# A change to a kernel

A Trainium2 kernel in raw Bass. Each change is traced through the code before it is run; then its result is given, and at the end why.

## The inputs

The reference program's inputs, by name, type and shape:

~~~text
x: float32 [12500, 64]
src: int32 [212500]
dst: int32 [212500]
edge_attr_64: float32 [212500, 64]
L0_gnn_W: float32 [64, 128]
L0_gnn_attn_l: float32 [2, 64]
L0_gnn_attn_r: float32 [2, 64]
L0_gnn_bn_gamma: float32 [64]
L0_gnn_bn_beta: float32 [64]
L1_gnn_W1: float32 [64, 64]
L1_gnn_a1s: float32 [64]
L1_gnn_a1d: float32 [64]
L1_gnn_b1: float32 [64]
L1_gnn_W2: float32 [64, 64]
L1_gnn_a2s: float32 [64]
L1_gnn_a2d: float32 [64]
L1_gnn_b2: float32 [64]
L1_gnn_W3: float32 [64, 64]
L1_gnn_a3s: float32 [64]
L1_gnn_a3d: float32 [64]
L1_gnn_b3: float32 [64]
~~~

## The kernel

This version passes the check below. Parts that the changes do not touch are left out, as marked.

~~~python
from contextlib import ExitStack
import concourse.bass as bass
from concourse import mybir
F32 = mybir.dt.float32
I32 = mybir.dt.int32
BF16 = mybir.dt.bfloat16
ALU = mybir.AluOpType
ACT = mybir.ActivationFunctionType
AX = mybir.AxisListType
P = 128
D = 64
ROWS = 125
NB = P
CUTS = 5
Q = 16
CAP = P * Q
GROUP = 4
BANK = 512
CHUNKS = -(-Q // GROUP)
RING = 4
# ... lines 21 to 23 left out
ROW = D + 3
INTS = 4
FLOATS = 2
def bcast(ap, axis, count):
    wide = ap.unsqueeze(axis)
    shape = list(wide.shape)
    shape[axis] = count
    return wide.to_broadcast(shape)
# ... lines 32 to 35 left out
        def sb(name, shape, dt=F32):
            return ctx.enter_context(nc.sbuf_tensor(name, shape, dt))
# ... lines 38 to 57 left out
def own_steps(eng, chain, base=0):
    count = {}
    def step(ins, signal=None):
        signal, before = (chain, base) if signal is None else (signal, 0)
        count[id(signal)] = count.get(id(signal), 0) + 1
        ins.then_inc(signal, 1)
        eng.wait_ge(signal, before + count[id(signal)])
    step.taken = lambda: count[id(chain)]
    return step
def list_units(nc, con, dst, unit_ints, unit_floats, n_nodes, n_edges, make_nodes):
    groups = -(-n_edges // CAP)
    blocks = -(-n_nodes // NB)
    rows = ROWS
    row_len = n_edges // rows
    per_part = unit_ints.shape[0] // P
    SUMS = 5
    assert rows * row_len == n_edges and dst.shape[0] >= groups * CAP
    assert SUMS * (per_part + 1) <= BANK and blocks <= groups <= P and groups < 256
    with ExitStack() as ctx:
        def sb(name, shape, dt=F32):
            return ctx.enter_context(nc.sbuf_tensor(name, shape, dt))
# ... lines 79 to 81 left out
        dst_rows = sb("dst_rows", [rows, row_len], I32)
        dst_after = sb("dst_after", [rows, 1], I32)
        dst_first = sb("dst_first", [groups, 1], I32)
        dst_next = sb("dst_next", [groups, 1], I32)
        dst_f = sb("dst_f", [rows, row_len])
        after_f = sb("after_f", [rows, 1])
        falls = sb("falls", [rows, row_len])
        fallen = sb("fallen", [rows, 1])
# ... lines 90 to 125 left out
        with nc.Block() as block:
            @block.sync
            def _(sp):
                def rows_from(off):
                    return dst[off:off + n_edges].rearrange("(p j) -> p j", p=rows)
# ... lines 131 to 175 left out
            def _(ve):
# ... lines 177 to 185 left out
                def find_spans():
# ... lines 187 to 191 left out
                    step(ve.tensor_scalar(all_units[:, :], group_id[:, :], float(blocks), float(groups),
                                          ALU.is_lt, ALU.mult))
                def count_units():
                    ve.wait_ge(falls_summed, 1)
                    step(ve.tensor_scalar(is_sorted[:, :], ps_falls[:, 0:1], 0.0, None, ALU.is_equal))
                    step(ve.tensor_scalar(unsorted[:, :], is_sorted[:, :], -1.0, 1.0, ALU.mult, ALU.add))
                    step(ve.tensor_scalar(steps[:, 2:3], span[:, :], is_sorted[0:groups, 0:1], None, ALU.mult))
# ... lines 199 to 202 left out
                    step(ve.scalar_tensor_tensor(steps[:, 1:2], units_extra[:, :], is_sorted[0:groups, 0:1],
                                                 all_units[:, :], ALU.mult, ALU.add), units_known)
# ... lines 205 to 213 left out
                def write_list():
# ... lines 215 to 219 left out
                    step(ve.scalar_tensor_tensor(node_step[:, :], rnd[:, :], is_sorted[:, 0:1], sums[:, :, 0],
                                                 ALU.mult, ALU.add))
                    step(ve.scalar_tensor_tensor(edge_step[:, :], rnd[:, :], unsorted[:, 0:1], sums[:, :, 0],
                                                 ALU.mult, ALU.add))
                    step(ve.scalar_tensor_tensor(node0[:, :], node_step[:, :], float(NB), sums[:, :, 2],
                                                 ALU.mult, ALU.add))
# ... lines 226 to 228 left out
                    step(ve.tensor_scalar(edge_step[:, :], edge_step[:, :], float(CAP), float((groups - 1) * CAP),
                                          ALU.mult, ALU.min))
# ... lines 231 to 260 left out
            def _(te):
                te.wait_ge(falls_counted, 1)
                te.matmul(ps_falls[:, 0:1], con.ones[0:rows, :], fallen[:, :]).then_inc(falls_summed, 1)
# ... lines 264 to 269 left out
                for c in range(per_part + 1):
                    ins = te.matmul(ps_sums[:, SUMS * c:SUMS * (c + 1)],
                                    past[0:groups - 1, c:c + (P - 1) * per_part + 1:per_part],
                                    steps_split[0:groups - 1, :])
                ins.then_inc(units_summed, 1)
# ... lines 275 to 277 left out
class LayerNorm:
    def __init__(self, ve, nodes):
        self.ve, self.n, self.step = ve, nodes, own_steps(ve, nodes.chain)
# ... lines 281 to 283 left out
    def centre(self, c):
        ve, n = self.ve, self.n
# ... lines 286 to 289 left out
        self.step(ve.scalar_tensor_tensor(x, bcast(mean, 2, D), -1.0 / D, x, ALU.mult, ALU.add), n.centred)
    def sum(self, c):
        ve, n = self.ve, self.n
# ... lines 293 to 295 left out
    def scale(self, c):
        ve, n = self.ve, self.n
# ... lines 298 to 301 left out
        self.step(ve.tensor_tensor(x, x, bcast(rstd, 2, D), ALU.mult), n.scaled)
class FirstNodes:
    def __init__(self, nc, con, ctx, x, attn_l, attn_r, w, table, heads):
        def sb(name, shape, dt=F32):
            return ctx.enter_context(nc.sbuf_tensor(name, shape, dt))
# ... lines 307 to 309 left out
        self.con, self.x, self.attn, self.w, self.table, self.heads = con, x, (attn_l, attn_r), w, table, heads
# ... lines 311 to 354 left out
    def extend(self, ve):
        step = own_steps(ve, self.w_made)
        ve.wait_ge(self.w_loaded, 64)
        step(ve.tensor_tensor(self.wp[:, :, :], self.wp[:, :, :], bcast(self.ws[:, :], 1, 2), ALU.mult))
# ... lines 359 to 405 left out
    def tensor(self, te, first, last):
        if first == 0:
            te.wait_ge(self.w_made, 5)
        for g in range(first, last):
            if g < self.groups:
# ... lines 411 to 414 left out
                for j in range(GROUP // 2):
                    b = g * GROUP + 2 * j
                    ins = te.transpose(self.ps_t[g % 2][:, j * ROWS:(j + 1) * ROWS],
                                       self.xs[:, b:b + 2, :].rearrange("p t d -> p (t d)"),
                                       self.con.ident[0:ROWS, 0:ROWS])
                ins.then_inc(self.turned, 1)
            if g >= 1:
# ... lines 422 to 424 left out
                for j in range(GROUP // 2):
                    at = 2 * j * self.width
                    ins = te.matmul(self.ps_o[(g - 1) % 2][0:ROWS, at:at + 2 * self.width],
                                    self.h_t[(g - 1) % 2][:, j * ROWS:(j + 1) * ROWS], self.pair_w[:, :])
                ins.then_inc(self.multiplied, 1)
# ... lines 430 to 436 left out
def make_extended(ve, step, ext):
    wx, a_s, a_d, wp = ext
    for k, a in enumerate((a_s, a_d)):
        step(ve.tensor_tensor(wp[:, :], wx[:, 0:D], a[:, :], ALU.mult))
        step(ve.tensor_reduce(wx[:, D + k:D + k + 1], wp[:, :], AX.X, ALU.add))
class MiddleNodes:
    def __init__(self, nc, con, ctx, x, gamma, beta, w, a_src, a_dst):
        def sb(name, shape, dt=F32):
            return ctx.enter_context(nc.sbuf_tensor(name, shape, dt))
# ... lines 446 to 469 left out
    def run(self, h_rows, x_rows, table):
# ... lines 471 to 483 left out
        with ExitStack() as ctx:
            def sb(name, shape, dt=F32):
                return ctx.enter_context(nc.sbuf_tensor(name, shape, dt))
# ... lines 487 to 509 left out
            with nc.Block() as block:
# ... lines 511 to 524 left out
                def _(ve):
                    step = own_steps(ve, chain)
                    def spread_out(c):
                        tile = hs[:, self.cols(c), :]
                        step(ve.tensor_tensor(tile, tile, bcast(node_mean[:, :], 1, nb // chunks), ALU.subtract),
                             spread)
                    def to_unit(c):
                        tile = hs[:, self.cols(c), :]
                        step(ve.tensor_tensor(tile, tile, bcast(root[:, :], 1, nb // chunks), ALU.mult))
                    def residual(c):
                        tile, x = hs[:, self.cols(c), :], xs[:, self.cols(c), :]
                        step(ve.tensor_tensor(tile, tile, bcast(self.bt[:, :], 1, nb // chunks), ALU.add))
# ... lines 537 to 539 left out
                    def centre(c):
                        x = xs[:, self.cols(c), :]
                        step(ve.tensor_reduce(mean[:, self.cols(c)], x, AX.X, ALU.add))
                        step(ve.scalar_tensor_tensor(hs[:, self.cols(c), :], bcast(mean[:, self.cols(c)], 2, D),
                                                     -1.0 / D, x, ALU.mult, ALU.add), centred)
# ... lines 545 to 552 left out
                    for k, a in enumerate((self.a_s, self.a_d)):
                        extend(ve.tensor_tensor(wp[:, :], self.wx[:, 0:D], a[:, :], ALU.mult))
# ... lines 555 to 560 left out
                    step(ve.tensor_scalar(node_mean[:, :], node_mean[:, :], 1.0 / self.n_nodes, None, ALU.mult))
# ... lines 562 to 567 left out
                    step(ve.tensor_tensor(root[:, :], root[:, :], self.gm[:, :], ALU.mult))
# ... lines 569 to 580 left out
                def _(ac):
                    def square(c, rows, ready, done):
                        ac.wait_ge(ready, c + 1)
                        ac.activation(sq[:, self.cols(c), :], rows[:, self.cols(c), :], ACT.Square).then_inc(done, 1)
# ... lines 585 to 594 left out
                    def scale_products(g):
# ... lines 596 to 598 left out
                        for j in range(GROUP):
                            b = g * GROUP + j
                            ins = ac.activation(rows_out[:, b, 1:ROW], ps_o[g % 2][0:ROWS, j * width:(j + 1) * width],
                                                ACT.Copy, scale=rstd[:, b:b + 1])
                        ins.then_inc(products_scaled, 1)
# ... lines 604 to 622 left out
                def _(te):
                    def sum_blocks(out, rows, cols, start, stop):
                        return te.matmul(out[0:ROWS, 0:(cols.stop - cols.start) * D], con.ones[0:ROWS, 0:ROWS],
                                         rows[:, cols, :].rearrange("p b d -> p (b d)"), start=start, stop=stop)
                    for c in range(chunks):
                        te.wait_ge(h_loaded[c], 16)
                        for cols in wide(self.cols(c).start, self.cols(c).stop):
                            ins = sum_blocks(ps_mean, hs, cols, cols.start == 0, cols.stop == nb)
                    ins.then_inc(summed, 1)
                    for c in range(chunks):
                        te.wait_ge(squared, c + 1)
                        for cols in wide(self.cols(c).start, self.cols(c).stop):
                            ins = sum_blocks(ps_var, sq, cols, cols.start == 0, cols.stop == nb)
                    ins.then_inc(var_summed, 1)
                    te.wait_ge(w_made, 7)
                    for g in range(groups + 1):
                        if g < groups:
# ... lines 640 to 643 left out
                            for j in range(GROUP // 2):
                                b = g * GROUP + 2 * j
                                ins = te.transpose(ps_t[g % 2][:, j * ROWS:(j + 1) * ROWS],
                                                   hs[:, b:b + 2, :].rearrange("p t d -> p (t d)"),
                                                   con.ident[0:ROWS, 0:ROWS])
                            ins.then_inc(turned, 1)
                        if g >= 1:
# ... lines 651 to 653 left out
                            for j in range(GROUP // 2):
                                at = 2 * j * width
                                ins = te.matmul(ps_o[(g - 1) % 2][0:ROWS, at:at + 2 * width],
                                                h_t[(g - 1) % 2][:, j * ROWS:(j + 1) * ROWS], pair_w[:, :])
                            ins.then_inc(multiplied, 1)
def heads_layer(nc, con, name, units, src, dst, table, out, middle, edge_attr, attn_l, w_out):
    unit_ints, unit_floats = units
    heads = 2
    row = D + 2 * heads
    part = D + 1
    vals = 2 * heads
    PARTS = 3
    PAIRS = Q // 2
    TURN_BANKS = 2
    IN_PSUM = GROUP
    HALVED = (Q - IN_PSUM) // 3
    IOTA_AT = P
    assert HALVED == IN_PSUM
    RESULT_AT, PROJ_AT, CARRY_AT = heads * part, heads * part + NB, heads * part + NB + D
    MAX_AT = BANK // 2
    MAX_IN_AT = Q * PARTS * vals
    assert CARRY_AT + heads * part <= BANK and MAX_IN_AT + heads <= MAX_AT
    with ExitStack() as ctx:
        def sb(tag, shape, dt=F32):
            return ctx.enter_context(nc.sbuf_tensor(f"{name}_{tag}", shape, dt))
        def ps(tag):
            return ctx.enter_context(nc.psum_tensor(f"{name}_{tag}", [P, BANK], F32))
        def sem(tag):
            return con.sem(f"{name}_{tag}")
        def ring(make, tag, *args):
            return [make(f"{tag}{k}", *args) for k in range(RING)]
        def after(h):
            return (h + 1) % RING
        def before(h, by=1):
            return (h - by) % RING
        unit_int = ring(sb, "unit_int", [1, INTS], I32)
        store_int = [sb(f"store_int{k}", [1, INTS], I32) for k in range(2)]
        unit_par = ring(sb, "unit_par", [P, FLOATS])
        idx = ring(sb, "idx", [P, Q], I32)
        dst_ids = ring(sb, "dst_ids", [P, Q], I32)
        rows_in = ring(sb, "rows_in", [P, Q, row])
        edges = ring(sb, "edges", [P, Q, D])
        own = ring(sb, "own", [NB, row])
        out_sb = ring(sb, "out_sb", [NB, D])
        dst_local = sb("dst_local", [P, Q])
        onehot = ring(sb, "onehot", [P, Q, NB])
        onehot_t = [sb(f"onehot_t{k}", [NB, CAP], BF16) for k in range(2)]
        mask = sb("mask", [P, Q, NB], BF16)
        masked = sb("masked", [P, heads, Q - IN_PSUM, NB])
        top = sb("top", [P, 2 * HALVED, NB])
        column_max = sb("column_max", [P, heads, NB])
        max_src = sb("max_src", [NB, heads])
        max_unit = sb("max_unit", [NB, heads])
        max_before = sb("max_before", [NB, heads])
        rescale = ring(sb, "rescale", [NB, heads])
        node_vals = sb("node_vals", [NB, vals])
        rest = sb("rest", [NB, vals])
# ... lines 711 to 717 stand in the diff
        inverse = sb("inverse", [NB, heads])
        result = sb("result", [NB, heads * D])
        result_t = sb("result_t", [heads * D, NB])
        pairs_t = sb("pairs_t", [P, PAIRS, P])
        edge_scores = sb("edge_scores", [P, Q, heads])
        scores_sum = sb("scores_sum", [P, Q, heads])
        w_cols = sb("w_cols", [P, heads * D])
        al = sb("al", [P, heads * D])
        wl = sb("wl", [P, heads])
        pair_w = sb("pair_w", [P, 2 * heads])
        w_heads = sb("w_heads", [P, D])
        ps_turn = [ps(f"ps_turn{g}") for g in range(TURN_BANKS)]
        ps_edge, ps_acc, ps_scores, ps_weights = ps("ps_edge"), ps("ps_acc"), ps("ps_scores"), ps("ps_weights")
        acc_ps, result_ps, proj_ps, carry_ps = (ps_acc[:, at:at + n] for at, n in (
            (0, heads * part), (RESULT_AT, NB), (PROJ_AT, D), (CARRY_AT, heads * part)))
        ps_masked = [ps(f"ps_masked{k}")[:, 0:IN_PSUM * NB].rearrange("p (t n) -> p t n", n=NB) for k in range(heads)]
        weights = ps_weights[:, 0:Q * heads].rearrange("p (t k) -> p t k", k=heads)
        iota = ps_weights[:, IOTA_AT:IOTA_AT + NB]
        carried_max = ps_edge[0:NB, MAX_IN_AT:MAX_IN_AT + heads]
        int_loaded, idx_loaded, meta_loaded, own_loaded, gathered, stored, edges_loaded = (
            ring(sem, tag) for tag in ("int_loaded", "idx_loaded", "meta_loaded", "own_loaded",
                                      "gathered", "stored", "edges_loaded"))
        rows_taken = ring(sem, "rows_taken")
        store_int_loaded = [sem(f"store_int_loaded{k}") for k in range(2)]
        w_loaded, w_made, state_set = sem("w_loaded"), sem("w_made"), sem("state_set")
        middle_loaded, x_loaded = sem("middle_loaded"), sem("x_loaded")
        chain = sem("chain")
        passed_sp, passed_gp, passed_te = sem("passed_sp"), sem("passed_gp"), sem("passed_te")
        local_made, onehot_built, turned, onehot_copied, mask_made, unit_used = (
            sem("local_made"), sem("onehot_built"), sem("turned"), sem("onehot_copied"), sem("mask_made"),
            sem("unit_used"))
        pairs_turned, pairs_copied, scored, scores_copied, scores_ready = (
            sem("pairs_turned"), sem("pairs_copied"), sem("scored"), sem("scores_copied"), sem("scores_ready"))
        masked_made, columns_maxed, maxima_turned = (
            sem("masked_made"), sem("columns_maxed"), sem("maxima_turned"))
        split_made, expanded, logits_made, weights_made, rescaled = (
            sem("split_made"), sem("expanded"), sem("logits_made"), sem("weights_made"), sem("rescaled"))
        rows_weighted, aggregated, acc_carried = sem("rows_weighted"), sem("aggregated"), sem("acc_carried")
        result_made, result_turned, result_copied, projected, out_made = (
            sem("result_made"), sem("result_turned"), sem("result_copied"), sem("projected"), sem("out_made"))
        def last_round(eng):
            last = eng.value_load(con.last_unit[0:1, 0:1], min_val=0, max_val=unit_ints.shape[0] - 2 * RING)
            return eng.snap(last // RING)
        def unit_rounds(eng):
            return eng.snap(last_round(eng) + 1)
        with nc.Block() as block:
            @block.sync
            def _(sp):
# ... lines 766 to 785 left out
                def load_edges(u, h, k, wait, node0, edge0):
# ... lines 787 to 793 left out
                    wait_used(rows_weighted, RING * k + h + 2 - RING, wait or h == RING - 1)
                    load_window(edges[h], edge_attr, edge0, edges_loaded[h])
# ... lines 796 to 798 left out
                def store(u, h, k):
# ... lines 800 to 802 left out
                    wait_apart(sp, stored[before(h)], 16 * k + 32 + 16 * (h > 0), passed_sp)
# ... lines 804 to 825 left out
                with sp.Fori(0, last) as i:
                    for h in range(RING):
                        n = sp.snap(RING * i + RING + h)
                        load_unit(n + RING, h, i + 2, True)
                        store(sp.snap(RING * i + RING - 2 + h), before(h, 2), sp.snap(i + 1) if h >= 2 else i)
# ... lines 831 to 855 left out
            def _(ve):
# ... lines 857 to 862 left out
                step(ve.tensor_tensor(al[:, :], al[:, :], w_cols[:, :], ALU.mult))
# ... lines 864 to 872 left out
                step(ve.memset(onehot[RING - 1][:, :, :], 0.0))
                step(ve.memset(edges[RING - 1][:, :, :], 0.0))
# ... lines 875 to 885 left out
                def build_onehot(n, h):
                    ve.wait_ge(local_made, n + 1)
                    ve.tensor_tensor(onehot[h][:, :, :], bcast(iota, 1, Q), bcast(dst_local[:, :], 2, NB),
                                     ALU.is_equal).then_inc(onehot_built, 1)
                def take_rows(i, h, n):
                    ve.wait_ge(gathered[h], 16 * Q * i + 16 * Q)
                    ve.wait_ge(scores_copied, n + 1)
                    ve.tensor_tensor(scores_sum[:, :, :], edge_scores[:, :, :], rows_in[h][:, :, D:D + heads],
                                     ALU.add).then_inc(scores_ready, 1)
                    ve.wait_ge(edges_loaded[h], 16 * i + 16)
                    ve.tensor_tensor(edges[h][:, :, :], edges[h][:, :, :], rows_in[h][:, :, 0:D], ALU.add
                                     ).then_inc(rows_taken[h], 1)
                def begin(i, h, step):
                    ve.wait_ge(own_loaded[h], 16 * i + 16)
                    step(ve.tensor_copy(node_vals[:, 0:heads], own[h][:, D + heads:row]))
                    ve.sem_inc(unit_used, 1)
                def head_max(n, hd, step):
                    ve.wait_ge(masked_made, 2 * heads * n + 2 * hd + 1)
                    low, middle_part, high = (slice(k * HALVED, (k + 1) * HALVED) for k in range(3))
                    step(ve.tensor_tensor(top[:, 0:HALVED, :], masked[:, hd, low, :], ps_masked[hd], ALU.max))
                    ve.wait_ge(masked_made, 2 * heads * n + 2 * hd + 2)
                    step(ve.tensor_tensor(top[:, HALVED:, :], masked[:, hd, middle_part, :], masked[:, hd, high, :],
                                          ALU.max))
                    step(ve.tensor_reduce(column_max[:, hd, :], top[:, :, :].rearrange("p t n -> p n t"), AX.X,
                                          ALU.max))
                    ve.sem_inc(columns_maxed, 1)
                def finish(n, step):
                    ve.wait_ge(acc_carried, heads * n + heads)
                    ve.wait_ge(aggregated, n + 2)
                    step(ve.tensor_tensor(acc[:, :], acc_in[:, :], acc_ps, ALU.add))
                    step(ve.tensor_scalar(inverse[:, :], acc[:, D::part], 1e-16, None, ALU.add))
                    step(ve.reciprocal(inverse[:, :], inverse[:, :]))
                    step(ve.tensor_scalar(result[:, 0:D], acc[:, 0:D], inverse[:, 0:1], None, ALU.mult))
                    ve.tensor_scalar(result[:, D:2 * D], acc[:, part:part + D], inverse[:, 1:2], None,
                                     ALU.mult).then_inc(result_made, 1)
                def node_maxima(n, h, step):
                    ve.wait_ge(maxima_turned, n + 1)
                    step(ve.tensor_reduce(max_src[:, :], ps_edge[0:NB, MAX_AT:MAX_AT + heads * P]
                                          .rearrange("p (h e) -> p h e", h=heads), AX.X, ALU.max))
                    step(ve.tensor_tensor(max_unit[:, :], node_vals[:, 0:heads], max_src[:, :], ALU.add))
                    step(ve.scalar_tensor_tensor(max_unit[:, :], max_unit[:, :], SLOPE, max_unit[:, :],
                                                 ALU.mult, ALU.max))
                    step(ve.tensor_tensor(node_vals[:, heads:vals], max_before[:, :], max_unit[:, :], ALU.max))
                    step(ve.tensor_copy(node_split[:, 0, :], node_vals[:, :]))
                    step(ve.tensor_tensor(rest[:, :], node_vals[:, :], node_split[:, 0, :], ALU.subtract))
                    step(ve.tensor_copy(node_split[:, 1, :], rest[:, :]))
                    ve.tensor_tensor(node_split[:, 2, :], rest[:, :], node_split[:, 1, :], ALU.subtract
                                     ).then_inc(split_made, 1)
                    step(ve.tensor_tensor(rescale[h][:, :], max_before[:, :], node_vals[:, heads:vals],
                                          ALU.subtract))
# ... lines 936 to 949 stand in the diff
                                          .rearrange("p (t s k) -> p t k s", s=PARTS, k=vals), AX.X, ALU.add))
                    step(ve.tensor_tensor(logits[:, :, :], scores_sum[:, :, :], edge_vals[:, :, 0:heads], ALU.add))
                    step(ve.scalar_tensor_tensor(logits[:, :, :], logits[:, :, :], SLOPE, logits[:, :, :],
                                                 ALU.mult, ALU.max))
                    step(ve.tensor_tensor(logits[:, :, :], logits[:, :, :], edge_vals[:, :, heads:vals],
                                          ALU.subtract))
                    ve.tensor_scalar(logits[:, :, :], logits[:, :, :], 0.0, None, ALU.min).then_inc(logits_made, 1)
                localize(0, 0)
                build_onehot(0, 0)
                with ve.Fori(0, rounds) as i:
                    for h in range(RING):
                        n = ve.snap(RING * i + h)
                        step = own_steps(ve, chain, ve.snap(n * STEPS))
                        take_rows(i, h, n)
                        begin(i, h, step)
                        localize(i + (h == RING - 1), after(h))
                        ve.wait_ge(weights_made, n + 1)
                        ve.wait_ge(aggregated, n + 1)
                        build_onehot(n + 1, after(h))
# ... lines 969 to 983 stand in the diff
                rounds = unit_rounds(ac)
                def copy_onehot(n, h, chunks):
                    for g in chunks:
                        cols = len(chunk_cols(g)) * P
                        ac.wait_ge(turned, CHUNKS * n + g + 1)
                        ac.activation(onehot_t[h % 2][:, g * BANK:g * BANK + cols],
                                      ps_turn[g % TURN_BANKS][0:NB, 0:cols], ACT.Copy).then_inc(onehot_copied, 1)
                def copy_pairs(n):
                    ac.wait_ge(pairs_turned, n + 1)
                    for j0 in range(0, PAIRS, GROUP):
                        j1 = min(j0 + GROUP, PAIRS)
                        ins = ac.activation(
                            pairs_t[:, j0:j1, :],
                            ps_turn[j0 // GROUP][:, 0:(j1 - j0) * P].rearrange("p (j e) -> p j e", e=P),
                            ACT.Copy)
                    ins.then_inc(pairs_copied, 1)
                def copy_scores(n):
                    ac.wait_ge(scored, n + 1)
                    ac.activation(edge_scores[:, :, :], ps_scores[:, 0:Q * heads]
                                  .rearrange("p (t k) -> p t k", k=heads), ACT.Copy
                                  ).then_inc(scores_copied, 1)
                def make_mask(n, h):
                    ac.wait_ge(onehot_built, n + 1)
                    ac.activation(mask[:, :, :], onehot[h][:, :, :], ACT.Copy, bias=-BIG, scale=BIG
                                  ).then_inc(mask_made, 1)
                def copy_result(n):
                    ac.wait_ge(result_turned, n + 1)
                    ac.activation(result_t[:, :], result_ps, ACT.Copy).then_inc(result_copied, 1)
                def carry_sums(n, h):
                    ac.wait_ge(rescaled, n + 1)
                    ac.wait_ge(result_turned, n + 1)
                    for hd in range(heads):
                        cols = slice(hd * part, (hd + 1) * part)
                        ac.activation(acc_in[:, cols], carry_ps[:, cols], ACT.Copy,
                                      scale=rescale[before(h)][:, hd:hd + 1]).then_inc(acc_carried, 1)
                def copy_out(i, h, n):
                    k = before(h, 2)
                    ac.wait_ge(projected, n + 1)
                    ac.wait_ge(stored[k], 16 * i + 16 + 16 * (h >= 2))
                    ac.activation(out_sb[k][:, :], proj_ps, ACT.Copy,
                                  scale=1.0 / heads).then_inc(out_made, 1)
                x_count = middle.load_x(ac, x_loaded)
                ac.sem_inc(weights_made, 1)
                ac.sem_inc(rescaled, 1)
                ac.sem_inc(acc_carried, 2)
                ac.sem_inc(out_made, 1)
                def make_masked(n, hd):
                    for t in range(Q):
                        tile = ps_masked[hd][:, t, :] if t < IN_PSUM else masked[:, hd, t - IN_PSUM, :]
                        ins = ac.activation(tile, mask[:, t, :], ACT.Identity, bias=scores_sum[:, t, hd:hd + 1])
                        if t % (2 * IN_PSUM) == 2 * IN_PSUM - 1:
                            ins.then_inc(masked_made, 1)
# ... lines 1036 to 1039 left out
                with ac.Fori(0, rounds) as i:
                    for h in range(RING):
# ... lines 1042 to 1056 left out
                        ac.activation(weights, logits[:, :, :], ACT.Exp).then_inc(weights_made, 1)
                        ac.activation(rescale[h][:, :], rescale[h][:, :], ACT.Exp).then_inc(rescaled, 1)
                for h in range(2):
                    n = ac.snap(RING * rounds + h)
                    if h == 0:
                        carry_sums(n, h)
                    copy_result(n)
                    copy_out(rounds, h, n)
                ac.wait_ge(x_loaded, x_count)
            @block.tensor
            def _(te):
                rounds = unit_rounds(te)
                def turn_pairs(n, k, h):
                    te.wait_ge(edges_loaded[h], 16 * k + 16)
                    if not isinstance(n, int) or n > 0:
                        te.wait_ge(onehot_copied, CHUNKS * n)
                    for j in range(PAIRS):
                        ins = te.transpose(ps_turn[j // GROUP][:, j % GROUP * P:(j % GROUP + 1) * P],
                                           edges[h][:, 2 * j:2 * j + 2, :].rearrange("p t d -> p (t d)"),
                                           con.ident[:, :])
                    ins.then_inc(pairs_turned, 1)
                def score_pairs(n):
                    te.wait_ge(pairs_copied, n + 1)
                    if not isinstance(n, int) or n > 0:
                        te.wait_ge(scores_copied, n)
                    for j in range(PAIRS):
                        at = 2 * heads * j
                        ins = te.matmul(ps_scores[:, at:at + 2 * heads], pairs_t[:, j, :], pair_w[:, :])
                    ins.then_inc(scored, 1)
                def turn_onehot(n, h, chunks):
                    te.wait_ge(onehot_built, n + 1)
                    te.wait_ge(pairs_copied, n + 1)
                    for g in chunks:
                        if g >= TURN_BANKS:
                            te.wait_ge(onehot_copied, CHUNKS * n + g - TURN_BANKS + 1)
                        for t in chunk_cols(g):
                            ins = te.transpose(ps_turn[g % TURN_BANKS][0:NB, t % GROUP * P:(t % GROUP + 1) * P],
                                               onehot[h][:, t, :], con.ident[:, :])
                        ins.then_inc(turned, 1)
                def turn_result(n, h):
                    te.wait_ge(out_made, n + 1)
                    wait_apart(te, result_made, n + 1, passed_te)
                    te.matmul(carry_ps, shift_mat[before(h)][:, :], acc[:, :])
                    te.transpose(result_ps, result[:, :], con.ident[0:NB, 0:NB]).then_inc(result_turned, 1)
                def project(n):
                    te.wait_ge(result_copied, n + 1)
                    te.matmul(proj_ps, result_t[:, :], w_heads[:, :]).then_inc(projected, 1)
                def aggregate(n, h):
# ... lines 1105 to 1111 stand in the diff
                te.wait_ge(w_made, 5)
                turn_pairs(0, 0, 0)
                turn_onehot(0, 0, range(CHUNKS))
                score_pairs(0)
                turn_pairs(1, 0, 1)
                with te.Fori(0, rounds) as i:
                    for h in range(RING):
                        n = te.snap(RING * i + h)
                        turn_onehot(n + 1, after(h), range(0, TURN_BANKS))
                        score_pairs(n + 1)
                        turn_onehot(n + 1, after(h), range(TURN_BANKS, CHUNKS))
                        te.wait_ge(columns_maxed, heads * n + heads)
                        for hd in range(heads):
                            ins = te.transpose(ps_edge[0:NB, MAX_AT + hd * P:MAX_AT + (hd + 1) * P],
                                               column_max[:, hd, :], con.ident[:, :])
                        ins.then_inc(maxima_turned, 1)
                        turn_result(n, h)
                        te.wait_ge(split_made, n + 1)
                        for t in range(Q):
                            te.matmul(ps_edge[:, PARTS * vals * t:PARTS * vals * (t + 1)],
                                      onehot_t[h % 2][:, t * P:(t + 1) * P],
                                      node_split[:, :, :].rearrange("p s k -> p (s k)"))
                        te.matmul(carried_max, shift_mat[after(h)][:, :], node_vals[:, heads:vals]
                                  ).then_inc(expanded, 1)
                        project(n)
                        turn_pairs(n + 2, i + (h >= 2), before(h, 2))
# ... lines 1138 to 1145 stand in the diff
    unit_ints, unit_floats = units
    part = D + 1
    src_at, dst_at = part, part + 1
    out_cols = D if residual is not None else ROW
    OFF = RING
    HALF, REST = Q // 2, 12
    THIRD = Q // 4
    STORES = 2 if residual is not None else 1
    N_OUT = out.shape[0]
    IOTA_AT, MROW_AT, MAX_AT, MAX_IN_AT = 0, P, 2 * P, 3 * P
    PROJ_AT, CARRY_AT = P, P
    with ExitStack() as ctx:
        def sb(tag, shape, dt=F32):
            return ctx.enter_context(nc.sbuf_tensor(f"{name}_{tag}", shape, dt))
        def ps(tag, banks=1):
            return ctx.enter_context(nc.psum_tensor(f"{name}_{tag}", [P, banks * BANK], F32))
        def sem(tag):
            return con.sem(f"{name}_{tag}")
        def ring(make, tag, *args):
            return [make(f"{tag}{k}", *args) for k in range(RING)]
        def two(make, tag, *args):
            return [make(f"{tag}{k}", *args) for k in range(2)]
        def after(h):
            return (h + 1) % RING
        def before(h, by=1):
            return (h - by) % RING
        unit_int = ring(sb, "unit_int", [1, INTS], I32)
        store_int = [sb(f"store_int{k}", [1, INTS], I32) for k in range(2)]
        unit_par = ring(sb, "unit_par", [P, FLOATS])
        idx = ring(sb, "idx", [P, Q], I32)
        dst_ids = ring(sb, "dst_ids", [P, Q], I32)
        rows_all = sb("rows_in", [P, RING, Q, ROW])
        rows_in = [rows_all[:, k, :, :] for k in range(RING)]
        own = ring(sb, "own", [NB, ROW])
        out_sb = ring(sb, "out_sb", [NB, out_cols])
        dst_local = sb("dst_local", [P, Q])
        er_wide = sb("er_wide", [NB, P])
        mask = two(sb, "mask", [P, Q, NB])
        score_sb = sb("score_sb", [P, THIRD, NB])
        small = sb("small", [P, Q - THIRD, NB])
        prob = two(sb, "prob", [P, Q, NB])
        top = sb("top", [P, THIRD, NB])
        column_max = sb("column_max", [P, NB])
        max_unit = sb("max_unit", [NB, 1])
        max_before = sb("max_before", [NB, 1])
        max_wide = sb("max_wide", [NB, P])
        rescale = ring(sb, "rescale", [NB, 1])
        self_max = sb("self_max", [NB, 1])
        self_row = two(sb, "self_row", [NB, part])
        shift_mat = two(sb, "shift_mat", [NB, NB])
        fresh = sb("fresh", [NB, 1])
        acc, acc_in = sb("acc", [NB, part]), sb("acc_in", [NB, part])
# ... lines 1198 to 1212 left out
        sums = [t[0:NB, 0:part] for t in ps_sums]
        carried = [t[0:NB, CARRY_AT:CARRY_AT + part] for t in ps_sums]
# ... lines 1215 to 1228 left out
        aggregated, acc_turned, acc_carried = sem("aggregated"), sem("acc_turned"), sem("acc_carried")
# ... lines 1230 to 1237 left out
        with nc.Block() as block:
            @block.sync
            def _(sp):
# ... lines 1241 to 1275 left out
                def store(u, h, k):
# ... lines 1277 to 1284 left out
                    wait_apart(sp, stored[before(h)], k16 * k + 2 * k16 + k16 * (h > 0), passed_sp)
# ... lines 1286 to 1309 left out
                with sp.Fori(0, last) as i:
                    for h in range(RING):
# ... lines 1312 to 1314 left out
                        store(sp.snap(RING * i + RING - 2 + h), before(h, 2), sp.snap(i + 1) if h >= 2 else i)
# ... lines 1316 to 1328 left out
            def _(gp):
# ... lines 1330 to 1336 left out
                with gp.Fori(0, rounds) as i:
                    for h in range(RING):
                        n = gp.snap(RING * i + h)
                        gp.wait_ge(aggregated, n + OFF - RING + 1)
# ... lines 1341 to 1344 left out
            def _(ve):
# ... lines 1346 to 1371 left out
                def build_mask(n, h, step):
                    tile = mask[h % 2][:, :, :]
                    ve.wait_ge(local_made, n + 1)
                    step(ve.tensor_tensor(tile, bcast(iota, 1, Q), bcast(dst_local[:, :], 2, NB), ALU.not_equal))
                    ve.wait_ge(er_turned, n + 1)
                    ve.scalar_tensor_tensor(tile, tile, -BIG, bcast(er_row, 1, Q), ALU.mult, ALU.add
                                            ).then_inc(mask_made, 1)
                def finish(i, h, n, step):
                    k = before(h, 2)
                    ve.wait_ge(rescaled, n + 1)
                    ve.wait_ge(aggregated, n + OFF - 1)
                    step(ve.scalar_tensor_tensor(acc[:, :], acc_in[:, :], rescale[k][:, 0:1], sums[h % 2],
                                                 ALU.mult, ALU.add))
# ... lines 1385 to 1388 left out
                    ve.scalar_tensor_tensor(result[:, :], acc[:, 1:part], inverse[:, 0:1], bias_sb[:, :],
                                            ALU.mult, ALU.add).then_inc(result_made, 1)
# ... lines 1391 to 1403 left out
                def begin(i, h, step):
# ... lines 1405 to 1410 left out
                    step(ve.scalar_tensor_tensor(self_max[:, :], self_max[:, :], SLOPE, self_max[:, :],
                                                 ALU.mult, ALU.max))
                    step(ve.scalar_tensor_tensor(max_before[:, :], self_max[:, :], fresh[:, 0:1], carried_max,
                                                 ALU.mult, ALU.add))
                    step(ve.tensor_scalar(row[:, :], own[h][:, 0:part], fresh[:, 0:1], None, ALU.mult))
                    ve.sem_inc(unit_used, 1)
                def weigh(i, n, h, step):
                    ve.wait_ge(scored, n + 1)
                    step(ve.tensor_tensor(top[:, :, :], score_sb[:, :, :], score_ps[:, 0:THIRD, :], ALU.max))
                    step(ve.tensor_tensor(top[:, :, :], top[:, :, :], score_ps[:, THIRD:2 * THIRD, :], ALU.max))
                    ve.tensor_tensor(top[:, :, :], top[:, :, :], score_ps[:, 2 * THIRD:3 * THIRD, :], ALU.max
                                     ).then_inc(tops_made, 1)
                    ve.wait_ge(tops_made, n + 1)
                    step(ve.tensor_tensor(top[:, 0:2, :], top[:, 0:2, :], top[:, 2:4, :], ALU.max))
                    ve.tensor_tensor(column_max[:, :], top[:, 0, :], top[:, 1, :], ALU.max
                                     ).then_inc(columns_maxed, 1)
                    tile = prob[h % 2]
                    step(ve.scalar_tensor_tensor(tile[:, 0:THIRD, :], score_sb[:, :, :], SLOPE, score_sb[:, :, :],
                                                 ALU.mult, ALU.max))
                    ve.wait_ge(shrunk, n + 1)
                    ve.tensor_tensor(tile[:, THIRD:Q, :], small[:, :, :], score_ps, ALU.max).then_inc(scores_taken, 1)
                    begin_sums(h, n, step)
                    make_shift(i + (h == RING - 1), after(h))
                    ve.wait_ge(maxima_turned, n + 1)
                    step(ve.tensor_reduce(max_unit[:, :], maxima, AX.X, ALU.max))
                    step(ve.scalar_tensor_tensor(max_unit[:, :], max_unit[:, :], SLOPE, max_unit[:, :],
                                                 ALU.mult, ALU.max))
                    ve.tensor_tensor(max_wide[:, :], max_before[:, :].to_broadcast([NB, P]),
                                     max_unit[:, :].to_broadcast([NB, P]), ALU.max).then_inc(max_made, 1)
                    ve.wait_ge(max_made, n + 1)
                    step(ve.tensor_tensor(rescale[h][:, :], max_before[:, :], max_wide[:, 0:1], ALU.subtract))
                    ve.wait_ge(max_turned, n + 1)
                    ve.wait_ge(scores_taken, n + 2)
                    ve.tensor_tensor(tile[:, :, :], tile[:, :, :], bcast(max_row, 1, Q), ALU.subtract
                                     ).then_inc(logits_made, 1)
# ... lines 1446 to 1448 left out
                with ve.Fori(0, rounds) as i:
                    for h in range(RING):
# ... lines 1451 to 1456 left out
                        weigh(i, n, h, step)
# ... lines 1458 to 1464 left out
            def _(ac):
# ... lines 1466 to 1476 left out
                def copy_out(i, h, n):
                    if residual is None:
                        k = before(h, 2)
# ... lines 1480 to 1490 left out
                with ac.Fori(0, rounds) as i:
                    for h in range(RING):
# ... lines 1493 to 1497 left out
                        for t in range(Q):
                            ins = ac.activation(score_sb[:, t, :] if t < THIRD else score_ps[:, t - THIRD, :],
                                                mask[h % 2][:, t, :], ACT.Identity,
                                                bias=rows_in[h][:, t, src_at:src_at + 1])
                        ins.then_inc(scored, 1)
# ... lines 1503 to 1514 left out
            def _(te):
# ... lines 1516 to 1534 left out
                def aggregate(slot, h, cols):
                    for t in cols:
                        rows = rows_all[:, bass.ds(slot, 1), t, 0:part].rearrange("p s d -> p (s d)")
                        ins = te.matmul(sums[h % 2], prob[h % 2][:, t, :], rows, start=t == 0, stop=t == Q - 1)
                    if Q - 1 in cols:
                        ins.then_inc(aggregated, 1)
                te.sem_inc(aggregated, OFF - 1)
# ... lines 1542 to 1547 left out
                with te.Fori(0, te.snap(RING // 2 * rounds)) as i:
                    for h in range(2):
# ... lines 1550 to 1553 left out
                        aggregate(slot, h - 1, range(0, HALF))
# ... lines 1555 to 1558 left out
                        aggregate(slot, h - 1, range(HALF, REST))
# ... lines 1560 to 1563 left out
                        aggregate(slot, h - 1, range(REST, Q))
# ... lines 1565 to 1567 left out
                aggregate(RING - 1, 1, range(Q))
# ... lines 1569 to 1571 left out
def graph_network(nc, n_nodes, n_edges, x, src, dst, edge_attr, w0, attn_l, attn_r, gamma, beta, w1, a1s,
# ... lines 1573 to 1576 left out
    rows = n_nodes + NB
# ... lines 1578 to 1580 left out
    h_in = dram("h_in", (rows, D + 4))
    h_heads, x_mid, last_rows = dram("h_heads", (rows, D)), dram("x_mid", (rows, D)), dram("last_rows", (3 * NB, D))
    tables = [dram(f"table{k}", (rows, ROW)) for k in range(3)]
    units = unit_ints, unit_floats
    with ExitStack() as ctx:
        con = Constants(nc, ctx)
        con.pads = [t[n_nodes:rows, :] for t in [h_in, x_mid] + tables]
# ... lines 1588 to 1619 left out
~~~

## The check

Each version is built for the chip and then run in the instruction-level simulator with its race detector on. The run must end, and the outputs must be finite and agree with the reference within bounds. A version can fail by a data race, a semaphore race, a deadlock, NaN or inf, wrong values, a read of memory that it has not written, or a refusal by the build. The simulator fills memory that was never written with NaN and refuses most reads of bytes that still belong to an earlier tile.

## Change 1, to the kernel above

~~~diff
--- before.py
+++ after.py
@@ -711,7 +711,7 @@
         node_split = sb("node_split", [NB, PARTS, vals], BF16)
         edge_vals = sb("edge_vals", [P, Q, vals])
         logits = sb("logits", [P, Q, heads])
-        weighted = sb("weighted", [P, Q, heads * part])
+        weighted = [sb(f"weighted{k}", [P, Q, heads * part]) for k in range(2)]
         acc, acc_in = sb("acc", [NB, heads * part]), sb("acc_in", [NB, heads * part])
         shift_mat = ring(sb, "shift_mat", [NB, NB])
         fresh = sb("fresh", [NB, 1])
@@ -936,14 +936,16 @@
                 def carry_maxima(step):
                     step(ve.scalar_tensor_tensor(max_before[:, :], fresh[:, :].to_broadcast([NB, heads]), -BIG,
                                                  carried_max, ALU.mult, ALU.add))
-                def weigh_rows(n, h):
-                    rows = edges[h]
+                def weigh_first(n, h):
                     ve.wait_ge(weights_made, n + 1)
-                    ve.wait_ge(aggregated, n + 2)
-                    for hd in range(heads):
-                        ve.tensor_tensor(weighted[:, :, hd * part:hd * part + D], rows[:, :, 0:D],
+                    ve.wait_ge(aggregated, n + 1)
+                    ve.tensor_tensor(weighted[h % 2][:, :, 0:D], edges[h][:, :, 0:D], bcast(weights[:, :, 0], 2, D),
+                                     ALU.mult)
+                def weigh_rest(h):
+                    for hd in range(1, heads):
+                        ve.tensor_tensor(weighted[h % 2][:, :, hd * part:hd * part + D], edges[h][:, :, 0:D],
                                          bcast(weights[:, :, hd], 2, D), ALU.mult)
-                    ve.tensor_copy(weighted[:, :, D::part], weights).then_inc(rows_weighted, 1)
+                    ve.tensor_copy(weighted[h % 2][:, :, D::part], weights).then_inc(rows_weighted, 1)
                 def edge_logits(n, step):
                     ve.wait_ge(expanded, n + 1)
                     step(ve.tensor_reduce(edge_vals[:, :, :], ps_edge[:, 0:Q * PARTS * vals]
@@ -969,15 +971,17 @@
                         head_max(n, 0, step)
                         finish(n, step)
                         head_max(n, 1, step)
+                        weigh_first(n, before(h))
                         node_maxima(n, h, step)
-                        weigh_rows(n, before(h))
+                        weigh_rest(before(h))
                         edge_logits(n, step)
                         carry_maxima(step)
                         assert step.taken() == STEPS, step.taken()
                 n = ve.snap(RING * rounds)
                 step = own_steps(ve, chain, ve.snap(n * STEPS))
+                weigh_first(n, RING - 1)
+                weigh_rest(RING - 1)
                 finish(n, step)
-                weigh_rows(n, RING - 1)
                 finish(ve.snap(n + 1), step)
             @block.scalar
             def _(ac):
@@ -1105,7 +1109,7 @@
                     te.wait_ge(out_made, n + 2)
                     te.wait_ge(rows_weighted, n + 1)
                     for t in range(Q):
-                        ins = te.matmul(acc_ps, onehot[h][:, t, :], weighted[:, t, :], start=t == 0, stop=t == Q - 1)
+                        ins = te.matmul(acc_ps, onehot[h][:, t, :], weighted[h % 2][:, t, :], start=t == 0, stop=t == Q - 1)
                     ins.then_inc(aggregated, 1)
                 te.sem_inc(aggregated, 2)
                 te.wait_ge(state_set, 10)
@@ -1138,8 +1142,8 @@
                         aggregate(n, before(h))
                 n = te.snap(RING * rounds)
                 turn_result(n, 0)
+                aggregate(n, RING - 1)
                 project(n)
-                aggregate(n, RING - 1)
                 turn_result(te.snap(n + 1), 1)
                 project(te.snap(n + 1))
 def plain_layer(nc, con, name, units, src, dst, table, out, bias, residual=None, last_rows=None, next_weights=None):
~~~

### Trace

1. The diff, hunk by hunk.
- Hunk 1: `weighted` becomes two SBUF tensors [128, 16, 130] fp32.
- Hunk 2: `weigh_rows` splits into `weigh_first` (head 0; waits `weights_made >= n+1`, and `aggregated >= n+1` in place of n+2) and `weigh_rest` (head 1, the weight columns, `rows_weighted`).
- Hunk 3: in the vector loop `weigh_first` moves ahead of `node_maxima`; in the tail both halves move ahead of `finish(n)`.
- Hunk 4: `aggregate` reads `weighted[h % 2]`.
- Hunk 5: in the tensor tail `aggregate(n, RING - 1)` moves ahead of `project(n)`.

2. Space and operands. The growth is 16 × 130 × 4 = 8320 bytes per partition. The total cannot be formed, since `middle` and `con` tensors are left out. The large printed tensors give onehot 32 KiB, rows_in 17, edges 16, masked 12, onehot_t 8, weighted 16.25, mask, top and pairs_t 4 each: about 115 KiB of roughly 208. Each new vector instruction has one PSUM input (`weights`), which is legal.

3. Slot agreement. Trip n calls `weigh_first(n, before(h))`, `weigh_rest(before(h))` and `aggregate(n, before(h))`. At n=0 the slot is 3 % 2 = 1, at n=1 it is 0, at n=5 it is 0 (before(1) = 0). In the tail (N = 4·rounds) both use 3 % 2 = 1, and trip N-1 uses before(3) = 2, slot 0. Writer and reader match. Columns 0:64, 65:129, 64 and 129 are all written before `rows_weighted`.

4. Is the weaker wait enough for `weighted`? `te.sem_inc(aggregated, 2)` starts the count at 2, so `aggregate(m)` brings it to m+3. The wait n+1 therefore means `aggregate(n-2)` is complete, the last reader of the same slot. At n=2: value 3, `aggregate(0)`, slot 1, and trip 2 writes before(2) % 2 = 1. In the tail N+1 means `aggregate(N-2)`, which read before(2) % 2 = 1. In the loop `finish(n)` has in any case already waited for n+2. The overwrite is closed by `ve.wait_ge(aggregated, n + 1)`.

5. Is `weigh_first`'s write finished before TensorE reads it? It carries no increment. `rows_weighted` comes from the later `tensor_copy` on the same engine. The Trainium skill, page "PSUM — Partial Sum Buffer", states that the VectorE queue is strict FIFO and that an increment attached to an instruction fires on its completion. In the loop, the `step` waits of `node_maxima` also lie between. The three writes are to disjoint columns and none reads another, so the same-engine stale-read hazard does not arise.

6. `weights` and `edges` reads. `weights_made >= n+1` (pre-incremented once) means the Exp of trip n-1 is done. The next Exp needs `logits_made` from `edge_logits(n)`, which still follows `weigh_rest`; its wait line is left out (1042 to 1056). `edges[before(h)]` was summed in `take_rows` of trip n-1, with many `step` waits since. Its reload waits on `rows_weighted`, still raised once per trip by the last reader. At n=0 `weights` and `edges[3]` are read in the same trip as before, only earlier; `edges[3]` comes from the printed memset.

7. Tail deadlock? Vector tail: `weigh_first(N)` needs `weights_made >= N+1` (the scalar loop's last Exp) and `aggregated >= N+1`; neither depends on tail work. `finish(N)` needs `aggregated >= N+2`, from the last loop trip, and `acc_carried >= 2N+2`. With the initial 2, `carry_sums(m)` gives 2m+4, so this is `carry_sums(N-1)`, a loop call.

8. Tensor tail, new order: `turn_result(N)`, `aggregate(N)`, `project(N)`. `aggregate` opens with `te.wait_ge(out_made, n + 2)`, that is N+2. Who raises `out_made`? `ac.sem_inc(out_made, 1)` once, then `copy_out`, one each.

9. Count of `copy_out` calls. `copy_out(i, h, n)` waits `projected >= n + 1`. `projected` has no printed pre-increment and `project(n)` raises it by one, so this is `project(n)`. The loop calls are in left-out lines, but the printed counts fix them: the loop's `aggregate(n)` needs `out_made >= n+2`, and TensorE calls `project(n)` just before it, once per trip. `copy_out(m)` thus brings `out_made` to m+2. At n=0: `turn_result(0)` needs 1 (the initial value), `project(0)` gives `projected` 1, `copy_out(0)` gives `out_made` 2, `aggregate(0)` passes. The tail agrees: calls at n = N and N+1 wait for `projected` N+1 and N+2, matching N loop projections plus two tail ones. `turn_result(N+1)` needs N+2, again `copy_out(N)`.

10. Could a further loop call have raised `out_made` to N+2 already? After the loop `projected` is N. Calls `copy_out(0..N-1)` give 1 + N. Any extra increment would let `aggregate(n)` pass before `proj_ps` is read out of `ps_acc`, the bank it writes, and printed code has only two increment sites. So the value on leaving the loop is N+1.

11. The cycle with rounds = 1, N = 4. After the loop: `projected` = 4, `out_made` = 5. TensorE runs `turn_result(4)` (needs `out_made` 5, `result_made` 5; both come), giving `result_turned` 5. It then stops at `wait_ge(out_made, 6)`. ScalarE runs `carry_sums(4, 0)` and `copy_result(4)`, then `copy_out(rounds, 0, 4)` stops at `ac.wait_ge(projected, 5)`. The only source of 5 is `project(4)`, which now stands behind the stopped wait in TensorE's stream. In the passing order `project(N)` came first, so the wait could be met. VectorE stops as well: `finish(N+1)` needs `aggregated >= N+3` = 7, while the value stays 6.

12. Anything earlier in the loop? `weigh_first` reads `ps_weights`, whose other users in the loop are ScalarE's Exp (step 6) and VectorE itself. It now precedes `split_made`, but waits only on values already waited for at the top of the trip (`weights_made`, `aggregated` at n+1), so no new cycle forms. The `STEPS` assertion is unchanged, as neither half calls `step`. The semaphore counts per trip are the same as before.

13. One tail race candidate: the tail `weigh_first` follows `carry_maxima`'s `step`, and reads `weights` after its wait, so that access is ordered.

14. Weighing. The double buffer and the weakened wait close on printed lines; the vector reorder closes too, in part on ScalarE's left-out loop lines. The tensor tail swap makes `aggregate(N)` wait for `copy_out(N)`, which waits for `project(N)`, queued behind `aggregate(N)`. This holds on every schedule and for every value of `rounds`. The residual doubt is an SBUF refusal from the 8320 extra bytes, or a detector complaint in the loop, both unlikely. The forecast is a deadlock at the end of `heads_layer`.

Verdict before the run: it deadlocks (chance of passing: 3 in 100).

### Result

The version deadlocked.

~~~text
DeadlockException: Deadlock detected!
simulate(): machine quiescent with 6 timeline(s) still parked — deadlock:
  Core 0: PE waits for ACT, ACT waits for PE.
  The program has branches, so an instruction said to be still to come may never run.
  Core 0: PE is stuck at I-3450 (EventSemaphore, just before kernel.py:1112): heads_out_made (Sem169) is 105 and must be >= 106. ACT I-2936 (Activation, kernel.py:1027) would add 1, but comes 1 instruction after I-10824, where ACT is stuck; 1 more instruction would add to it.
  Core 0: ACT is stuck at I-10824 (FusedRegOps, just before kernel.py:1027): heads_projected (Sem168) is 104 and must be >= 105. PE I-3468 (Matmult, kernel.py:1107) would add 1, but comes 17 instructions after I-3450, where PE is stuck; 1 more instruction would add to it.
  Core 0: DVE is stuck at I-2547 (TensorTensor, kernel.py:915): heads_aggregated (Sem163) is 106 and must be >= 107. PE I-3466 (Matmult, kernel.py:1112) would add 1, but comes 16 instructions after I-3450, where PE is stuck.
  Core 0: PL is stuck at I-3490 (EventSemaphore, just before kernel.py:52): barrier_Pool_Activation_PE_DVE_SP_gather (Sem96) is 0 and must be >= 4. SP I-3487 (Drain) would add 1, but comes 40 instructions after I-1502, where SP is stuck; 35 more instructions would add to it.
  Core 0: SP is stuck at I-1502 (EventSemaphore, just before kernel.py:805): heads_out_made (Sem169) is 105 and must be >= 106. ACT I-2936 (Activation, kernel.py:1027) would add 1, but comes 1 instruction after I-10824, where ACT is stuck; 1 more instruction would add to it.
~~~

## Trying a fix

Steps 8 to 11 found this fault. `heads_out_made` at 105 against 106 is `out_made` at N+1 for N = 104, and `heads_projected` at 104 against 105 is the missing `project(104)`, 17 instructions behind PE's stop. A repair has to put that call ahead of `aggregate(n, RING - 1)` again.

~~~diff
--- before.py
+++ after.py
@@ -1143,6 +1143,6 @@
                 n = te.snap(RING * rounds)
                 turn_result(n, 0)
+                project(n)
                 aggregate(n, RING - 1)
-                project(n)
                 turn_result(te.snap(n + 1), 1)
                 project(te.snap(n + 1))
~~~

With `project(n)` first, `projected` reaches 105, `copy_out` raises `out_made` to 106, and `aggregate` passes; the last `finish` then gets 107. The double buffer and the earlier head 0 product stay. The tail `weigh_first` and `weigh_rest` before `finish(n)` wait only on loop work. The loop already ran to its end in the simulator, so space and loop races are no longer likely to refuse it. What remains is a race or value fault in the tail. Chance of passing: 91 in 100.

The patched version passed the check.

The run confirms that `project(n)` ahead of `aggregate(n, RING - 1)` lets the tail end with right outputs; the patched version was not run on a chip. The patch cures the fault. It gives up only the swap in the tensor tail, an order the waits never allowed. The two `weighted` buffers, the weaker wait and the earlier head 0 product stay; they passed together.

## Why change 1 failed

The deciding rule comes from the code: `aggregate(n)` needs `copy_out(n)`, which needs `project(n)`, so `project(n)` must come first in TensorE's stream. The kernel before the change has the same waits, and that order protected them.

A chip would hang too (not run): the waits cannot be met on any schedule, and the Trainium skill, page "Debugging Trainium Hangs", names an unsatisfiable set of semaphore waits as a usual cause of hangs.

The trace in hindsight. The forecast was right, by the right cause, and step 11 decided it. Steps 6, 7, 9 and 10 rested in part on ScalarE's left-out loop lines; the message bears out the counts of steps 9 and 10, and VectorE's stall in the last `finish` bears out step 7. One detail of step 6 was wrong: the instruction that raises `rows_weighted` is not the last reader of `edges`, but the `tensor_copy` behind that reader in the same queue, which reads only `weights`; the reload is ordered all the same. The build and the 104 loop trips settle the doubts of step 14 about SBUF space and a detector complaint in the loop, for the simulator. The failing version never reached the tail `aggregate` on `weighted[h % 2]`; the patched version ran it and passed.

To carry over. When two calls on one engine's stream are swapped in raw Bass, list the waits of the call moved earlier and follow each semaphore through the other engines back to its source. If that source is the call now placed later, as `project(n)` is for `out_made`, the engines wait on each other for ever.
